# A change to a kernel

A Trainium2 kernel in raw Bass. Each change is traced through the code before it is run; then its result is given, and at the end why.

## The inputs

From the reference program:

~~~python
kernel_name = 'mk_decoder_preln_d1_seqx_r8_14d6cb'
~~~

The reference program's inputs, by name, type and shape:

~~~text
x: float32 [8, 128, 256]
ctx_2048: float32 [8, 128, 256]
L0_attn_W_dq: float32 [256, 128]
L0_attn_W_uq: float32 [128, 224]
L0_attn_W_qr: float32 [128, 32]
L0_attn_W_dkv: float32 [256, 170]
L0_attn_W_ukv: float32 [170, 480]
L0_attn_W_kr: float32 [256, 32]
L0_attn_W_o: float32 [256, 256]
L0_attn_q_ln_w: float32 [128]
L0_attn_q_ln_b: float32 [128]
L0_attn_kv_ln_w: float32 [170]
L0_attn_kv_ln_b: float32 [170]
L0_xattn_Wh: float32 [2, 128, 128]
L0_xattn_wg_w: float32 [256, 256]
L0_xattn_wo_w: float32 [256, 256]
L0_xattn_gn_gamma: float32 [256]
L0_xattn_gn_beta: float32 [256]
L0_ffn_gate_w: float32 [16, 256]
L0_ffn_w_gate_up: float32 [16, 256, 352]
L0_ffn_w_down: float32 [16, 176, 256]
L0_ffn_shared_gate_up: float32 [256, 704]
L0_ffn_shared_down: float32 [352, 256]
~~~

## The kernel

This version passes the check below. Parts that the changes do not touch are left out, as marked.

~~~python
import numpy as np
import concourse.bass as bass
from concourse import mybir
from contextlib import ExitStack
T = 128
B = 8
D = 256
KD = D // 128
H, DH = 16, 16
HN = 14
NOPE = HN * DH
ROPE = (H - HN) * DH
QP = D // 2
KP = 2 * D // 3
KPH = KP // 2
MW = QP + KP + 2 * ROPE
QW = D + ROPE
CH = 4
NC = H // CH
HD = 128
XH = D // HD
E = 16
I = 176
IH = I // 2
SI = 2 * I
SLOTS = 2 * B * T
# ... lines 27 to 32 stand in the diff
EARLY = 6
C_ID, C_ROPE, C_HEAD, C_DECAY = 0, 128, 128 + 4 * DH, 128 + 4 * DH + 8
C_IOTA = C_DECAY + XH * T
C_N = C_IOTA + E
R_THR, R_LOW, R_BLK, R_SLOT, R_TOK, R_DUMMY = (int(v) for v in np.cumsum([0, B, E * E, BLOCKS, T, 2 * B]))
R_N = R_DUMMY + BLOCKS
def constants():
# ... lines 40 to 42 left out
    freqs = (1.0 / 10000.0 ** (np.arange(0, DH, 2, dtype=np.float32) / DH)).astype(np.float32)
    ang = p.astype(np.float32)[:, None] * freqs[None, :]
    cos, sin = np.cos(ang), np.sin(ang)
    c[:, C_ROPE:C_ROPE + 4 * DH] = np.concatenate([cos, cos, cos, cos, -sin, sin, -sin, sin], 1)
    c[:, C_HEAD:C_HEAD + 8] = p[:, None] // DH == np.arange(8)[None, :]
# ... lines 48 to 54 left out
def routing_constants():
# ... lines 56 to 58 left out
    c[:, R_LOW:R_LOW + E * E] = (np.arange(E)[None, :] < np.arange(E)[:, None]).reshape(1, -1)
# ... lines 60 to 65 left out
def bf16_constants():
    p = np.arange(128)
    c = np.concatenate([np.where(p[None, :] <= p[:, None], 0.0, MASKED), p[:, None] < p[None, :]], 1)
    return c.astype(mybir.dt.np(mybir.dt.bfloat16))
def decoder_layer(nc, x, ctx_in, table, table_b, table_r, w_m, w_q, w_kv, w_out, ln_q, ln_kv, wh, wg, wo, gn,
# ... lines 71 to 74 left out
    with ctx:
        def sb(name, shape, dt=f32):
            return ctx.enter_context(nc.sbuf_tensor(name, shape, dt))
        def sem(name):
            return ctx.enter_context(nc.semaphore(name))
# ... lines 80 to 82 left out
        wm_s = sb("wm_s", [128, KD, MW])
        idf = tab[:, C_ID:C_ID + 128]
# ... lines 85 to 90 left out
        wkv_s = sb("wkv_s", [KPH, 2, NOPE + D])
# ... lines 92 to 106 left out
        cv_s = sb("cv_s", [128, B, XH, HD])
        kbd = sb("kbd", [128, 2, 2, 8, T])
        xh = sb("xh", [128, 2, D])
        xT = sb("xT", [128, 2, KD, T])
        lat = sb("lat", [128, 2, QP + KP])
# ... lines 112 to 130 stand in the diff
        ve = sb("ve", [128, 2, 2, 1])
        rs = sb("rs", [128, 2, 2, 1])
        agp = sb("agp", [128, 2, 2, 2, 2])
        vep = sb("vep", [128, 2, 2, 2])
        rsp = sb("rsp", [128, 2, 2, 2])
# ... lines 136 to 140 left out
        bank = [ctx.enter_context(nc.psum_tensor(f"bank{i}", [128, 512], f32)) for i in range(8)]
        NX = 3
        XPARTS = [(0, 1), (1, 3), (3, 8)]
        ld_x = [sem(f"ld_x{i}") for i in range(NX)]
        (ld_table, ld_table_b, ld_w_m, ld_w_q, ld_w_kv, ld_ln, ld_w_out, ld_ctx0, ld_ctx1, ld_wh,
         ld_wg_wo, ld_gate, ld_shared, ld_gate_up, ld_down) = [sem(n) for n in (
            "ld_table ld_table_b ld_w_m ld_w_q ld_w_kv ld_ln ld_w_out ld_ctx0 ld_ctx1 ld_wh ld_wg_wo ld_gate "
            "ld_shared ld_gate_up ld_down").split()]
        ld_table_r, ld_identity = sem("ld_table_r"), sem("ld_identity")
# ... lines 150 to 171 stand in the diff
            "dve_decayed pe_mix dve_mix_var pool_mix_rstd dve_mix_normed pe_mix_T act_mix_T pool_gated "
            "pe_cross_out dve_x2_var pool_x2_rstd dve_ffn_in pe_ffn_in_T act_ffn_in_T pe_logits").split()]
        act_x2, pe_shared_up = sem("act_x2"), sem("pe_shared_up")
        (dve_logits, act_router_exp, dve_top2, pe_counts, dve_block_experts) = [sem(n) for n in (
            "dve_logits act_router_exp dve_top2 pe_counts dve_block_experts").split()]
        dve_slot_hot, pe_slot_table, dve_rows, dma_ffn_in = [sem(n) for n in "dve_slot_hot pe_slot_table dve_rows dma_ffn_in".split()]
        (pe_shared_gate, act_shared_silu, dve_shared_hidden, pe_shared_T, act_shared_T, pe_shared_down,
         dve_shared_added) = [sem(n) for n in (
            "pe_shared_gate act_shared_silu dve_shared_hidden pe_shared_T act_shared_T pe_shared_down "
            "dve_shared_added").split()]
        dma_gathered = [sem(f"dma_gathered{i}") for i in range(RB)]
        dma_scattered = [sem(f"dma_scattered{i}") for i in range(RB)]
        (pe_block_T, dve_block_T, pe_expert_up, act_expert_silu, dve_hidden, pe_hidden_T, act_hidden_T,
         pe_expert_down, dve_expert_out) = [sem(n) for n in (
            "pe_block_T dve_block_T pe_expert_up act_expert_silu dve_hidden pe_hidden_T act_hidden_T "
            "pe_expert_down dve_expert_out").split()]
        dma_token_outputs = [sem(f"dma_token_outputs{i}") for i in range(B)]
        dve_first_sum, dve_second_sum, dma_out = sem("dve_first_sum"), sem("dve_second_sum"), sem("dma_out")
# ... lines 190 to 195 left out
        ptr = [prT[:].rearrange("p r h t -> p (r h t)"), 0]
        qtr = [qkT[:].rearrange("p r h t -> p (r h t)"), 0]
        qkr = [qk[:].rearrange("p r t -> p (r t)"), 0]
# ... lines 199 to 201 left out
        yT = [xT, bxT]
        zT = [oT, prr[0][:, 0:KD * 2 * T].rearrange("p (k b t) -> p k b t", k=KD, b=2)]
# ... lines 204 to 234 left out
        yg = [half.rearrange("p (r k d) -> p r k d", r=B // 2, k=2) for half in
# ... lines 236 to 246 left out
        def _(sp):
# ... lines 248 to 258 left out
            sp.dma_start(wkv_s[:], w_kv.rearrange("(k p) n -> p k n", p=KPH)).then_inc(ld_w_kv, 16)
# ... lines 260 to 263 left out
            sp.dma_start(wout_s[:], w_out.rearrange("(k p) n -> p k n", p=128)).then_inc(ld_w_out, 16)
# ... lines 265 to 279 left out
            sp.wait_ge(pe_scores, NC * B)
# ... lines 281 to 287 left out
                sp.wait_ge(dma_scattered[r], 16 * len(range(r, BLOCKS, RB)))
            for t in range(B):
                sp.dma_start(yg[t],
                             expert_out[0:SLOTS, :].rearrange("(k b p) d -> b p k d", k=2, b=B)[t]).then_inc(dma_token_outputs[t], 16)
            sp.wait_ge(dma_out, 16 * B)
# ... lines 293 to 299 stand in the diff
                nc.gpsimd.tensor_tensor(rs[:, kind, b % 2, :], ve[:, kind, b % 2, :], halfpow[:, 0:1],
                                        ALU.pow).then_inc(done, 1)
            def rsqrt_latent(b):
                pool.wait_ge(dve_latents_var, b + 1)
                nc.gpsimd.tensor_tensor(rs2[:, b % 2, :], ve2[:, b % 2, :], halfpow[:], ALU.pow).then_inc(pool_latents_rstd, 1)
            def expand(b, g):
                pool.wait_ge(act_qk_T, b + 1)
                if b >= 2:
                    pool.wait_ge(pe_scores, NC * (b - 2) + 2 * (g + 1))
                nc.gpsimd.tensor_tensor(
# ... lines 310 to 319 stand in the diff
                    rsqrt_latent(i + 2)
                if tiles(i + 1):
                    expand(i + 1, 0)
                if 0 < i + 3 < B:
                    rsqrt(LX, i + 3, dve_x_var, pool_x_rstd)
                if tiles(i + 1):
                    expand(i + 1, 1)
            def rsqrt_pair(kind, q, ready, done):
                pool.wait_ge(ready, q + 1)
                nc.gpsimd.tensor_tensor(rsp[:, kind, q % 2, :], vep[:, kind, q % 2, :], halfpow[:], ALU.pow).then_inc(done, 1)
            def gate_mix(q):
# ... lines 331 to 334 left out
                nc.gpsimd.tensor_tensor(zT[q % 2][:], qx_s[:, 2 * q:2 * q + 2, 0:KD, :].rearrange("p b k t -> p k b t"),
                                        yT[q % 2][:], ALU.mult).then_inc(pool_gated, 1)
# ... lines 337 to 349 left out
            for f in range(2):
                last = nc.gpsimd.tensor_tensor(
                    num_b[:, f].rearrange("p (k t) b -> p k t b", k=2), num.rearrange("p (k t) b -> p k t b", k=2),
                    tabr[:, R_TOK + f * B:R_TOK + (f + 1) * B].unsqueeze(1).unsqueeze(3).to_broadcast([128, 2, B, BLOCKS]),
                    ALU.mult)
# ... lines 355 to 370 left out
        def _(pe):
            mm, tr = nc.tensor.matmul, nc.tensor.transpose
            def front_transpose(b):
                pe.wait_ge(dve_x_normed, b + 1)
                if b >= 5:
                    pe.wait_ge(act_cross_queries, b - 4)
                for k in range(KD):
                    last = tr(bank[5][:, k * T:(k + 1) * T], xh[:, b % 2, k * 128:(k + 1) * 128], idf)
                last.then_inc(pe_x_T, 1)
            def front_project(b):
                pe.wait_ge(act_x_T, b + 1)
                if b >= 1:
                    pe.wait_ge(dve_queries, b)
                for k in range(KD):
                    last = mm(bank[4][:, 0:MW], xT[:, b % 2, k, :], wm_s[:, k, :], start=k == 0, stop=k == KD - 1)
                last.then_inc(pe_latents, 1)
            def latent_transpose(b):
                pe.wait_ge(dve_latents_normed, b + 1)
                tr(bank[4][:, 0:T], lat[:, b % 2, 0:QP], idf)
                for k in range(2):
                    last = tr(bank[4][0:KPH, (k + 1) * T:(k + 2) * T],
                              lat[:, b % 2, QP + k * KPH:QP + (k + 1) * KPH], idf)
# ... lines 393 to 400 stand in the diff
                mm(bank[4][:, 0:QW], cqT[:, b % 2, :], wq_s[:], start=True, stop=True).then_inc(pe_queries, 1)
            def qk_transpose(b):
                pe.wait_ge(dve_queries, b + 1)
                pe.wait_ge(act_keys_values, b + 1)
                pe.wait_ge(act_x_T, min(b + 2, B))
                for k in range(4):
                    last = tr(bank[5][:, k * T:(k + 1) * T], qk[:, b % 2, k * 128:(k + 1) * 128], idf)
                last.then_inc(pe_qk_T, 1)
            def scores(n):
                b, c = n // NC, n % NC
                g = c // 2
                if c == 0:
                    pe.wait_ge(act_qk_T, b + 1)
                if c % 2 == 0:
                    pe.wait_ge(pool_keys_spread, 2 * b + g + 1)
                if n >= 2:
                    pe.wait_ge(dve_masked, n - 1)
                h0 = (c % 2) * CH
                o = bank[n % 2][:].rearrange("p (h k) -> p h k", h=CH)
                mm(o, qkT[:, b % 2, g, :], kbd[:, b % 2, g, h0:h0 + CH, :], start=True, stop=True).then_inc(pe_scores, 1)
            def prob_transpose(n):
                pe.wait_ge(act_exp, n + 1)
                if n >= 1:
                    pe.wait_ge(act_probs_T, n)
                for h in range(CH):
                    last = tr(bank[2][:, h * T:(h + 1) * T], pr_s[:, n % 2, h, :], idf)
                last.then_inc(pe_probs_T, 1)
            def weigh_values(n):
                b, c = n // NC, n % NC
# ... lines 430 to 454 stand in the diff
            def cross_transpose(b):
                pe.wait_ge(dve_x1_normed, b + 1)
                for k in range(KD):
                    last = tr(out_bank(b)[:, k * T:(k + 1) * T], xb[:, b % 2, k * 128:(k + 1) * 128], idf)
                last.then_inc(pe_x1_T, 1)
            def cross_queries(b):
                pe.wait_ge(act_x1_T, b + 1)
                pe.wait_ge(act_qk_T, min(b + 4, B))
                if b == B - 1:
                    pe.wait_ge(dve_masked, NC * B)
                for h in range(XH):
                    last = mm(bank[5 if b < B - 1 else 1][:, h * T:(h + 1) * T], wh_s[:, h, :], qx_s[:, b, XH + h, :],
                              start=True, stop=True)
                last.then_inc(pe_cross_queries, 1)
            def cross_scores(b):
                pe.wait_ge(act_cross_queries, b + 1)
                for h in range(XH):
                    last = mm(bank[7][:, h * T:(h + 1) * T], ck_s[:, h, b, :], qx_s[:, b, h, :],
                              start=b == 0 and h == 0, stop=b == B - 1, skip_group_check=True)
                last.then_inc(pe_cross_scores, 1)
            def ctx_part(g, step):
                if step == 0:
                    pe.wait_ge((ld_ctx0, ld_ctx1)[g], 16)
                    for h in range(XH):
                        for j in range(4):
                            last = tr(bank[6 + h][:, j * T:(j + 1) * T], cs[:, 4 * g + j, h * HD:(h + 1) * HD], idf)
                        last.then_inc(pe_ctx_T, 1)
                if step == 1:
                    pe.wait_ge(ld_wh, 16)
                    for h in range(XH):
# ... lines 485 to 487 left out
                        mm(bank[h][:], wh_s[:, h, :], cT[:, h, :, :], start=True, stop=True).then_inc(pe_ctx_keys, 1)
                if step == 2:
                    pe.wait_ge(act_ctx_keys, XH * (g + 1))
                    for j in range(4):
                        for h in range(XH):
                            last = mm(bank[1 + j // 2][:, (j % 2) * D + h * HD:(j % 2) * D + (h + 1) * HD],
# ... lines 494 to 496 left out
            def gates(q, m):
                if q < 2 and m == 0:
                    pe.wait_ge(act_gates, 1) if q else pe.wait_ge(dve_queries, B)
                if q == 3 and m == 0:
                    pe.wait_ge(act_cross_queries, B - 1)
                for k in range(KD):
                    last = mm(bank[gate_bank[q]][:, 2 * m * T:2 * (m + 1) * T], wg_s[:, k, m * 128:(m + 1) * 128],
# ... lines 504 to 506 left out
            def cross_residual(q):
                if q == 0:
                    pe.wait_ge(act_x1_T, B - 1)
                if q >= 2:
                    pe.wait_ge(act_x2, q - 1)
                mm(bank[cross_bank[q % 2]][:], idf, x1_s[:, 2 * q:2 * q + 2, :].rearrange("p b d -> p (b d)"),
                   start=True, stop=False, skip_group_check=True)
            tiles = lambda b: 0 <= b < B
            def attention(n):
                if 0 <= n < NC * B:
                    scores(n)
                if 0 <= n - 2 < NC * B:
                    prob_transpose(n - 2)
                if 0 <= n - 3 < NC * B:
# ... lines 521 to 541 left out
            for i in range(B):
# ... lines 543 to 545 left out
                attention(NC * i)
                if tiles(i + 1):
                    keys_values(i + 1)
                if tiles(i + 2):
                    front_transpose(i + 2)
                if i == 0:
                    pe.wait_ge(act_ctx_values, 4)
                attention(NC * i + 1)
                if tiles(i - 2):
                    out_project(i - 2)
# ... lines 556 to 561 stand in the diff
                    cross_transpose(i - 2)
                if tiles(i - 3):
                    cross_scores(i - 3)
                if i == B - 2:
                    gates(0, 0)
                attention(NC * i + 3)
                if i == B - 2:
# ... lines 569 to 576 stand in the diff
                    cross_queries(i - 2)
            out_project(B - 2)
# ... lines 579 to 588 stand in the diff
            gates(2, 0)
            gates(2, 1)
            cross_transpose(B - 1)
            cross_queries(B - 1)
            gates(3, 0)
            cross_scores(B - 1)
            cross_residual(0)
            def cross_mix(q):
                pe.wait_ge(dve_decayed, 1)
                o = bank[mix_bank[q]][:].rearrange("p (b h e) -> p b h e", b=2, h=XH)
                for h in range(XH):
                    last = mm(o[:, :, h, :], aT[:, h, :], cv_s[:, 2 * q:2 * q + 2, h, :],
                              start=h == 0, stop=h == XH - 1, skip_group_check=True)
                last.then_inc(pe_mix, 1)
            def mix_transpose(q):
                pe.wait_ge(dve_mix_normed, q + 1)
                pe.wait_ge(act_mix_T, q) if q else pe.wait_ge(act_gates, 3)
                for b in range(2):
                    for k in range(KD):
                        last = tr(bank[2][:, (2 * k + b) * T:(2 * k + b + 1) * T],
                                  yh[q % 2][:, b, k * 128:(k + 1) * 128], idf)
                last.then_inc(pe_mix_T, 1)
            def cross_out(q):
                pe.wait_ge(pool_gated, q + 1)
                for b in range(2):
                    for k in range(KD):
                        last = mm(bank[cross_bank[q % 2]][:, b * D:(b + 1) * D], zT[q % 2][:, k, b, :], wo_s[:, k, :],
                                  start=False, stop=b == 1 and k == KD - 1, skip_group_check=True)
                last.then_inc(pe_cross_out, 1)
            def ffn_transpose(q):
# ... lines 619 to 621 left out
                for b in range(2):
                    for k in range(KD):
                        last = tr(bank[4][:, (2 * k + b) * T:(2 * k + b + 1) * T],
                                  x1_s[:, 2 * q + b, k * 128:(k + 1) * 128], idf)
                last.then_inc(pe_ffn_in_T, 1)
            def router(q):
                pe.wait_ge(act_ffn_in_T, q + 1)
                for b in (2 * q, 2 * q + 1):
                    for k in range(KD):
                        last = mm(bank[5][:, b * E:(b + 1) * E], xfT[:, k, b, :], gate_s[:, k, :],
                                  start=k == 0, stop=k == KD - 1)
                last.then_inc(pe_logits, 1)
            def shared_gate(b):
                pe.wait_ge(act_ffn_in_T, b // 2 + 1)
                pe.wait_ge(dve_shared_hidden, b - 1) if b >= 2 else pe.wait_ge(act_x2, (b + 1) * PAIRS // 2)
                for k in range(KD):
                    last = mm(bank[shared_bank[b % 2][0]][:, 0:SI], xfT[:, k, b, :], sgu_s[:, k, 0:SI],
                              start=k == 0, stop=k == KD - 1)
                last.then_inc(pe_shared_gate, 1)
            def shared_up(b):
                for k in range(KD):
                    last = mm(bank[shared_bank[b % 2][1]][:, 0:SI], xfT[:, k, b, :], sgu_s[:, k, SI:2 * SI],
                              start=k == 0, stop=k == KD - 1)
                last.then_inc(pe_shared_up, 1)
            def shared_transpose(b):
                pe.wait_ge(dve_shared_hidden, b + 1)
                pe.wait_ge(act_shared_T, b) if b else pe.wait_ge(act_ffn_in_T, PAIRS)
                for k in range(3):
                    r = min(128, SI - k * 128)
                    last = tr(bank[4][0:r, k * T:(k + 1) * T], sh[:, b % 2, k * 128:k * 128 + r], idf)
                last.then_inc(pe_shared_T, 1)
            def shared_down(b):
# ... lines 654 to 656 left out
                for k in range(3):
                    r = min(128, SI - k * 128)
                    last = mm(bank[0][:, 0:D], shT[0:r, b % 2, k, :], sdn_s[0:r, k, :], start=k == 0, stop=k == 2)
                last.then_inc(pe_shared_down, 1)
            def count_pairs():
# ... lines 662 to 664 left out
                for t in range(B - 1):
                    mm(rank[:, (t + 1) * E:].rearrange("p (t e) -> p t e", e=E), onesb[:],
                       mb[:, t:t + 1, :].to_broadcast([128, B - 1 - t, E]), start=t == 0, stop=False,
                       skip_group_check=True)
                mm(rank, trib, mb[:].rearrange("p t e -> p (t e)"), start=False, stop=True, skip_group_check=True)
# ... lines 670 to 714 left out
            def step(i, j, nth):
                par = j % 2
# ... lines 717 to 796 left out
                shared_down(b)
        @block.scalar
        def _(act):
            copy = lambda o, i: nc.scalar.activation(o, i, ACT.Copy)
            def exps(n):
# ... lines 802 to 810 stand in the diff
                if b >= 2:
                    act.wait_ge(pe_qk_T, b - 1)
# ... lines 813 to 824 stand in the diff
                    act.wait_ge(pe_latents, b - 1)
                copy(xT[:, b % 2, :, :].rearrange("p k t -> p (k t)"), bank[5][:, 0:D]).then_inc(act_x_T, 1)
            def qkT_out(b):
                act.wait_ge(pe_qk_T, b + 1)
                if b >= 2:
                    act.wait_ge(pe_scores, NC * (b - 1))
                    act.wait_ge(pool_keys_spread, 2 * (b - 1))
                copy(qkT[:, b % 2, :, :].rearrange("p k t -> p (k t)"), bank[5][:, 0:4 * T]).then_inc(act_qk_T, 1)
            def prT_out(n):
                act.wait_ge(pe_probs_T, n + 1)
                if n >= 2:
                    act.wait_ge(pe_weighed, n - 1)
                copy(prT[:, n % 2, :, :].rearrange("p k t -> p (k t)"), bank[2][:]).then_inc(act_probs_T, 1)
            def x1T_out(b):
                act.wait_ge(pe_x1_T, b + 1)
                copy(qx_s[:, b, XH:XH + KD, :].rearrange("p k t -> p (k t)"),
                     bank[3 if b < B - 1 else 0][:, 0:D]).then_inc(act_x1_T, 1)
            def queries_out(b):
                act.wait_ge(pe_cross_queries, b + 1)
                copy(qx_s[:, b, 0:XH, :].rearrange("p k t -> p (k t)"),
                     bank[5 if b < B - 1 else 1][:, 0:XH * T]).then_inc(act_cross_queries, 1)
            def gates_out(q):
                act.wait_ge(pe_gates, q + 1)
                act.wait_ge(pe_cross_scores, 2 * (q + 1))
                nc.scalar.activation(qx_s[:, 2 * q:2 * q + 2, 0:KD, :], bank[gate_bank[q]][:].rearrange("p (k b t) -> p b k t", k=KD, b=2),
                                     ACT.Relu).then_inc(act_gates, 1)
            def latents_out(b):
# ... lines 852 to 854 left out
                nc.scalar.activation(cqT[:, b % 2, :], bank[4][:, 0:T], ACT.Identity, scale=lnq_s[:, 0:1], bias=lnq_s[:, 1:2])
                for k in range(2):
                    last = nc.scalar.activation(ckvT[:, b % 2, k, :], bank[4][0:KPH, (k + 1) * T:(k + 2) * T],
                                                ACT.Identity, scale=lnkv_s[:, k, 0:1], bias=lnkv_s[:, k, 1:2])
                last.then_inc(act_latents, 1)
            def ctx_out(g, step):
                if step == 0:
                    for h in range(XH):
# ... lines 863 to 865 left out
                        copy(cT[:, h, :, :].rearrange("p j t -> p (j t)"), bank[6 + h][:]).then_inc(act_ctx_T, 1)
                if step == 1:
                    for h in range(XH):
                        act.wait_ge(pe_ctx_keys, XH * g + h + 1)
                        copy(ck_s[:, h, 4 * g:4 * g + 4, :].rearrange("p j t -> p (j t)"), bank[h][:]).then_inc(act_ctx_keys, 1)
                if step == 2:
                    for j in range(2):
                        act.wait_ge(pe_ctx_values, 2 * g + j + 1)
                        copy(cv_s[:, 4 * g + 2 * j:4 * g + 2 * j + 2, :, :].rearrange("p j h t -> p (j h t)"),
                             bank[1 + j][:]).then_inc(act_ctx_values, 1)
            tiles = lambda b: 0 <= b < B
            def attention(n):
                if 0 <= n - 2 < NC * B:
                    prT_out(n - 2)
                if 0 <= n < NC * B:
# ... lines 881 to 894 left out
            for i in range(B):
                attention(NC * i)
                if tiles(i + 1):
                    kv_out(i + 1)
                if tiles(i + 2):
# ... lines 900 to 913 stand in the diff
                if i == B - 2:
                    gates_out(0)
                if tiles(i - 2):
                    queries_out(i - 2)
            attention(NC * B)
# ... lines 919 to 925 stand in the diff
            queries_out(B - 1)
            gates_out(3)
            def yT_out(q):
                act.wait_ge(pe_mix_T, q + 1)
                if q >= 2:
                    act.wait_ge(pool_gated, q - 1)
                for k in range(KD):
                    last = nc.scalar.activation(yT[q % 2][:, k, :, :].rearrange("p b t -> p (b t)"),
                                                bank[2][:, 2 * k * T:2 * (k + 1) * T],
                                                ACT.Identity, scale=gn_s[:, k, 0:1], bias=gn_s[:, k, 1:2])
                last.then_inc(act_mix_T, 1)
            def xfT_out(q):
                act.wait_ge(pe_ffn_in_T, q + 1)
                copy(xfT[:, :, 2 * q:2 * q + 2, :], bank[4][:].rearrange("p (k b t) -> p k b t", k=KD, b=2)).then_inc(act_ffn_in_T, 1)
            def x2_out(q):
                act.wait_ge(pe_cross_out, q + 1)
                copy(x_s[:, 2 * q:2 * q + 2, :].rearrange("p b d -> p (b d)"), bank[cross_bank[q % 2]][:]).then_inc(act_x2, 1)
# ... lines 943 to 947 left out
            def shT_out(b):
# ... lines 949 to 951 left out
                copy(shT[:, b % 2, 0:2, :].rearrange("p k t -> p (k t)"), bank[4][:, 0:2 * T])
                copy(shT[0:SI - 256, b % 2, 2, :], bank[4][0:SI - 256, 2 * T:3 * T]).then_inc(act_shared_T, 1)
# ... lines 954 to 975 left out
            def silu(i, par, first=False):
# ... lines 977 to 979 left out
                nc.scalar.activation(bs[:, par, :], bank[2 + par][:, 0:I], ACT.Silu).then_inc(act_expert_silu, 1)
            def hT_out(i, par, first=False):
# ... lines 982 to 984 left out
                copy(bhT[:, par, :, :].rearrange("p k t -> p (k t)"), bank[1][0:IH, 0:2 * T]).then_inc(act_hidden_T, 1)
# ... lines 986 to 1005 left out
        def _(dve):
            V = nc.vector
            count = [0]
            def link(ins):
                count[0] += 1
                ins.then_inc(chain, 1)
                dve.wait_ge(chain, count[0])
            def variance(kind, b, src, eps, done):
                link(V.bn_stats(st[:, 0, :], src))
                link(V.bn_aggr(ag[:, kind, b % 2, :], st[:, 0, :]))
                V.tensor_scalar_add(ve[:, kind, b % 2, :], ag[:, kind, b % 2, 1:2], eps).then_inc(done, 1)
            def normalize(kind, b, o, src):
                return V.tensor_scalar(o, src, ag[:, kind, b % 2, 0:1], rs[:, kind, b % 2, :], ALU.subtract, ALU.mult)
# ... lines 1019 to 1021 left out
            def x_normalize(b):
                dve.wait_ge(pool_x_rstd, b + 1)
# ... lines 1024 to 1026 left out
            def mask_max(n):
                s = bank[n % 2][:].rearrange("p (h k) -> p h k", h=CH)
                dve.wait_ge(pe_scores, n + 1)
                if n >= 2:
                    dve.wait_ge(act_exp, n - 1)
                V.scalar_tensor_tensor(sc_s[:, n % 2, :, :], s, DH ** -0.5, maskb.unsqueeze(1).to_broadcast([128, CH, T]),
# ... lines 1033 to 1040 stand in the diff
                dve.wait_ge(pe_queries, b + 1)
# ... lines 1042 to 1048 stand in the diff
                link(V.bn_stats(st[:, 1, :], bank[4][:, QP:QP + KP]))
                V.bn_aggr(ag2[:, b % 2, 0, :], st[:, 0, :])
                link(V.bn_aggr(ag2[:, b % 2, 1, :], st[:, 1, :]))
                V.tensor_scalar_add(ve2[:, b % 2, :], ag2[:, b % 2, :, 1], LN_EPS).then_inc(dve_latents_var, 1)
            def latent_normalize(b):
                if b >= 2:
                    dve.wait_ge(pe_latents_T, b - 1)
                    dve.wait_ge(pe_qk_T, b - 1)
                dve.wait_ge(pool_latents_rstd, b + 1)
# ... lines 1058 to 1072 stand in the diff
                dve.wait_ge(dve_x1, b + 1)
                variance(LX1, b, x1_s[:, b, :], LN_EPS, dve_x1_var)
            def x1_normalize(b):
                dve.wait_ge(pool_x1_rstd, b + 1)
                if b >= 2:
                    dve.wait_ge(pe_x1_T, b - 1)
                normalize(LX1, b, xb[:, b % 2, :], x1_s[:, b, :]).then_inc(dve_x1_normed, 1)
# ... lines 1080 to 1084 left out
            tiles = lambda b: 0 <= b < B
            def chunk(n):
                if 0 <= n < NC * B:
                    mask_max(n)
            for i in range(-2, B):
# ... lines 1090 to 1095 stand in the diff
                if tiles(i - 2):
                    residual_attention(i - 2)
                    x1_normalize(i - 2)
                chunk(NC * i + 2)
                if tiles(i + 2):
                    latent_variance(i + 2)
                if tiles(i - 1):
                    out_normalize(i - 1)
                if tiles(i + 2):
                    latent_normalize(i + 2)
# ... lines 1106 to 1111 stand in the diff
            residual_attention(B - 1)
            x1_normalize(B - 1)
            dve.wait_ge(pe_cross_scores, B)
            link(V.tensor_tensor(atmp, bank[7][:, 0:XH * T].rearrange("p (h t) -> p h t", h=XH),
                                 tab[:, C_DECAY:C_DECAY + XH * T].rearrange("p (h t) -> p h t", h=XH), ALU.mult))
            link(V.scalar_tensor_tensor(aT, atmp, -1.0, atmp, ALU.mult, ALU.max))
            V.tensor_scalar_max(aT, aT, 1.0).then_inc(dve_decayed, 1)
            def variance_pair(kind, q, src, eps, done):
                V.bn_stats(st[:, 0, :], src[:, 0, :])
                link(V.bn_stats(st[:, 1, :], src[:, 1, :]))
                V.bn_aggr(agp[:, kind, q % 2, 0, :], st[:, 0, :])
                link(V.bn_aggr(agp[:, kind, q % 2, 1, :], st[:, 1, :]))
                V.tensor_scalar_add(vep[:, kind, q % 2, :], agp[:, kind, q % 2, :, 1], eps).then_inc(done, 1)
            def normalize_pair(kind, q, o, src):
                for b in range(2):
                    last = V.tensor_scalar(o[:, b, :], src[:, b, :], agp[:, kind, q % 2, b, 0:1],
                                           rsp[:, kind, q % 2, b:b + 1], ALU.subtract, ALU.mult)
# ... lines 1129 to 1148 left out
            def shared_mul(b):
# ... lines 1150 to 1153 left out
                V.tensor_tensor(sh[:, b % 2, :], bank[shared_bank[b % 2][1]][:, 0:SI], sg[:, b % 2, :],
                                ALU.mult).then_inc(dve_shared_hidden, 1)
# ... lines 1156 to 1174 left out
            iota = tab[:, C_IOTA:C_IOTA + E].unsqueeze(1).to_broadcast([128, B, E])
            wide = lambda s: s.unsqueeze(2).to_broadcast([128, B, E])
# ... lines 1177 to 1180 left out
            link(V.reduce_max(s8[:, 4, :], logits, AX.X))
            V.tensor_tensor(lg, logits, wide(s8[:, 4, :]), ALU.subtract).then_inc(dve_logits, 1)
            dve.wait_ge(act_router_exp, 1)
            link(V.reduce_sum(s8[:, 5, :], ex, AX.X))
            link(V.reciprocal(s8[:, 6, :], s8[:, 5, :]))
            link(V.tensor_tensor(prob, ex, wide(s8[:, 6, :]), ALU.mult))
            def best(k):
                link(V.reduce_max(top_w[k], prob, AX.X))
                link(V.tensor_tensor(t128[:, 0], prob, wide(top_w[k]), ALU.is_lt))
                link(V.scalar_tensor_tensor(t128[:, 1], t128[:, 0], float(E), iota, ALU.mult, ALU.add))
                link(V.tensor_reduce(top_i[k], t128[:, 1], op=ALU.min, axis=AX.X))
                link(V.tensor_tensor(oh[:, k], iota, wide(top_i[k]), ALU.is_equal))
# ... lines 1193 to 1216 left out
            link(V.tensor_single_scalar(posi[:, 2, :], posi[:, 0, :], T.bit_length() - 1, op=ALU.logical_shift_right))
            link(V.tensor_copy(posf[:, 1:3, :], posi[:, 1:3, :]))
            shared_mul(3)
            shared_add(2)
            V.tensor_tensor(num, tabr[:, R_BLK:R_BLK + BLOCKS].unsqueeze(1).to_broadcast([128, 2 * B, BLOCKS]),
                                 posf[:, 2, :].unsqueeze(2).to_broadcast([128, 2 * B, BLOCKS]), ALU.is_equal).then_inc(dve_block_hot, 1)
            V.tensor_tensor(hot, tabr[:, R_SLOT:R_SLOT + T].unsqueeze(1).to_broadcast([128, 2 * B, T]),
                            posf[:, 1, :].unsqueeze(2).to_broadcast([128, 2 * B, T]), ALU.is_equal).then_inc(dve_slot_hot, 1)
            shared_mul(4)
            shared_add(3)
            link(V.tensor_tensor(bcmp, nb[0:1, 1, :].unsqueeze(1).to_broadcast([1, BLOCKS, E]),
                                 tabr[0:1, R_BLK:R_BLK + BLOCKS].unsqueeze(2).to_broadcast([1, BLOCKS, E]), ALU.is_le))
            link(V.reduce_sum(be[:, 0, :], bcmp, AX.X))
# ... lines 1230 to 1232 left out
            link(V.tensor_copy(ids[:, 0, :], second_n))
            link(V.tensor_tensor(ids[:, 1, :], best_n, ids[:, 0, :], ALU.add))
            link(V.tensor_scalar(ids[:, 2, :], ids[:, 0, :], 0.0, float(B * T), ALU.is_gt, ALU.mult))
            V.tensor_scalar(idx[:, 0, :], ids[:, 1, :], -1.0, 0.0, ALU.add, ALU.max)
            link(V.scalar_tensor_tensor(ids[:, 3, :], ids[:, 1, :], 0.0, tabr[:, R_DUMMY:R_DUMMY + BLOCKS],
                                        ALU.is_equal, ALU.mult))
            link(V.tensor_tensor(ids[:, 3, :], ids[:, 3, :], ids[:, 2, :], ALU.add))
# ... lines 1240 to 1243 left out
            def bT_out(i, par, first=False):
# ... lines 1245 to 1247 left out
                V.tensor_copy(bxT[:, par, :, :].rearrange("p k t -> p (k t)"), bank[6 + par][:, 0:D]).then_inc(dve_block_T, 1)
            def h_mul(i, par, first=False):
# ... lines 1250 to 1252 left out
                V.tensor_tensor(bh[:, par, :], bank[2 + par][:, I:2 * I], bs[:, par, :], ALU.mult).then_inc(dve_hidden, 1)
            def y_out(i, par, slot, nth):
# ... lines 1255 to 1257 left out
                V.tensor_copy(by[:, slot, :], bank[4 + par][:, 0:D]).then_inc(dve_expert_out, 1)
# ... lines 1259 to 1282 left out
            for t in range(0, B, 2):
# ... lines 1284 to 1288 left out
                for k in range(2):
                    for u in (t, t + 1):
                        dve.wait_ge(dve_first_sum, u + 1) if k else dve.wait_ge(dma_token_outputs[u], 16)
                        V.scalar_tensor_tensor(x_s[:, u, :], yg[u][:, k, :], top_w[k][:, u:u + 1], x_s[:, u, :],
                                               ALU.mult, ALU.add).then_inc(dve_second_sum if k else dve_first_sum, 1)
def kernel(**inputs):
    import numpy as _np
    import concourse.bacc as _bacc
# ... lines 1297 to 1302 stand in the diff
    arrays = {
        "x": g["x"],
        "ctx_in": g["ctx_2048"],
        "table": constants(),
        "table_b": bf16_constants(),
# ... lines 1308 to 1315 stand in the diff
        "wg": g["L0_xattn_wg_w"],
        "wo": g["L0_xattn_wo_w"],
        "gn": _np.stack([g["L0_xattn_gn_gamma"], g["L0_xattn_gn_beta"]], 1),
        "gate": g["L0_ffn_gate_w"].T,
# ... lines 1320 to 1326 left out
    for name, v in arrays.items():
        v = _np.ascontiguousarray(v)
        feed[f"in_{name}"] = v
        args.append(nc.dram_tensor(f"in_{name}", v.shape, _mybir.dt.from_np(v.dtype), kind="ExternalInput").ap())
# ... lines 1331 to 1334 left out
~~~

## The check

Each version is built for the chip and then run in the instruction-level simulator with its race detector on. The run must end, and the outputs must be finite and agree with the reference within bounds. A version can fail by a data race, a semaphore race, a deadlock, NaN or inf, wrong values, a read of memory that it has not written, or a refusal by the build. The simulator fills memory that was never written with NaN and refuses most reads of bytes that still belong to an earlier tile.

## Change 1, to the kernel above

~~~diff
--- before.py
+++ after.py
@@ -27,6 +27,7 @@
 BLOCKS = (SLOTS + E * (T - 1)) // T
 LN_EPS, GN_EPS = 1e-5, 1e-3
 MASKED = -1e30
+VB = 8 * 2 * DH + DH
 DUMMY = SLOTS
 RB = 4
 PAIRS = B // 2
@@ -112,19 +113,21 @@
         cqT = sb("cqT", [128, 2, T])
         ckvT = sb("ckvT", [KPH, 2, 2, T])
         qk = sb("qk", [128, 2, 2 * D])
-        rope_t = sb("rope_t", [128, 2, 2, 2 * ROPE])
-        v_s = sb("v_s", [128, 3, H, DH + 1])
+        rope_t = sb("rope_t", [128, 2, 2 * ROPE])
+        v_s = sb("v_s", [128, 3, 2, VB])
         qkT = sb("qkT", [128, 2, 4, T])
         mx = sb("mx", [128, 2, CH])
         sc_s = sb("sc_s", [128, 2, CH, T])
         pr_s = sb("pr_s", [128, 2, CH, T])
         prT = sb("prT", [128, 2, CH, T])
         rden = sb("rden", [128, 2, H])
-        o_s = sb("o_s", [128, 2, D])
+        den = sb("den", [128, 2, H])
         oT = sb("oT", [128, 2, KD, T])
         xb = sb("xb", [128, 2, D])
         bxT = sb("bxT", [128, 2, KD, T])
         cs = qx_s[:].rearrange("p b k t -> p (b k t)")[:, 0:B * D].rearrange("p (b d) -> p b d", b=B)
+        rdx = bxT[:, 1].rearrange("p k t -> p (k t)")
+        rdT = bxT[:, 0].rearrange("p k t -> p (k t)")
         cT = pr_s[:].rearrange("p r h t -> p (r h t)").rearrange("p (h j t) -> p h j t", h=XH, j=4)
         st = sb("st", [128, 2, 6])
         ag = sb("ag", [128, 2, 2, 2])
@@ -150,22 +153,22 @@
         dve_block_hot, pool_block_numbers = sem("dve_block_hot"), sem("pool_block_numbers")
         set_ones, set_pool = sem("set_ones"), sem("set_pool")
         (pe_x_T, pe_latents, pe_latents_T, pe_keys_values, pe_queries, pe_qk_T, pe_scores, pe_probs_T,
-         pe_weighed, pe_attn_T, pe_attn_out, pe_x1_T, pe_cross_queries, pe_cross_scores) = [sem(n) for n in (
+         pe_weighed, pe_rden_T, pe_attn_out, pe_x1_T, pe_cross_queries, pe_cross_scores) = [sem(n) for n in (
             "pe_x_T pe_latents pe_latents_T pe_keys_values pe_queries pe_qk_T pe_scores pe_probs_T pe_weighed "
-            "pe_attn_T pe_attn_out pe_x1_T pe_cross_queries pe_cross_scores").split()]
+            "pe_rden_T pe_attn_out pe_x1_T pe_cross_queries pe_cross_scores").split()]
         pe_gates, act_gates = sem("pe_gates"), sem("act_gates")
         pe_ctx_T, pe_ctx_keys, pe_ctx_values = sem("pe_ctx_T"), sem("pe_ctx_keys"), sem("pe_ctx_values")
         chain = sem("chain")
         (dve_x_var, dve_x_normed, dve_queries, dve_masked, dve_row_max, dve_x1, dve_x1_var,
-         dve_x1_normed, dve_latents_var, dve_latents_normed, dve_attn_normed) = [sem(n) for n in (
+         dve_x1_normed, dve_latents_var, dve_latents_normed, dve_attn_normed, dve_rden) = [sem(n) for n in (
             "dve_x_var dve_x_normed dve_queries dve_masked dve_row_max dve_x1 dve_x1_var dve_x1_normed "
-            "dve_latents_var dve_latents_normed dve_attn_normed").split()]
-        (act_exp, act_keys_values, act_attn_T, act_x_T, act_qk_T, act_probs_T, act_x1_T,
+            "dve_latents_var dve_latents_normed dve_attn_normed dve_rden").split()]
+        (act_exp, act_keys_values, act_rden_T, act_x_T, act_qk_T, act_probs_T, act_x1_T,
          act_cross_queries, act_latents, act_ctx_T, act_ctx_keys, act_ctx_values) = [sem(n) for n in (
-            "act_exp act_keys_values act_attn_T act_x_T act_qk_T act_probs_T act_x1_T act_cross_queries "
+            "act_exp act_keys_values act_rden_T act_x_T act_qk_T act_probs_T act_x1_T act_cross_queries "
             "act_latents act_ctx_T act_ctx_keys act_ctx_values").split()]
-        (pool_x_rstd, pool_latents_rstd, pool_x1_rstd, pool_keys_spread) = [sem(n) for n in (
-            "pool_x_rstd pool_latents_rstd pool_x1_rstd pool_keys_spread").split()]
+        (pool_x_rstd, pool_latents_rstd, pool_x1_rstd, pool_keys_spread, pool_rden_spread) = [sem(n) for n in (
+            "pool_x_rstd pool_latents_rstd pool_x1_rstd pool_keys_spread pool_rden_spread").split()]
         (dve_decayed, pe_mix, dve_mix_var, pool_mix_rstd, dve_mix_normed, pe_mix_T, act_mix_T,
          pool_gated, pe_cross_out, dve_x2_var, pool_x2_rstd, dve_ffn_in, pe_ffn_in_T, act_ffn_in_T,
          pe_logits) = [sem(n) for n in (
@@ -293,7 +296,7 @@
         @block.gpsimd
         def _(pool):
             nc.gpsimd.memset(halfpow[:], -0.5).then_inc(set_pool, 1)
-            nc.gpsimd.memset(v_s[:, :, :, DH:DH + 1], 1.0).then_inc(set_pool, 1)
+            nc.gpsimd.memset(v_s[:], 0.0).then_inc(set_pool, 1)
             pool.wait_ge(set_pool, 2)
             def rsqrt(kind, b, ready, done):
                 pool.wait_ge(ready, b + 1)
@@ -310,10 +313,18 @@
                     kbd[:, b % 2, g, :, :],
                     qkT[:, b % 2, 2 + g, :].unsqueeze(1).to_broadcast([128, 8, T]),
                     tab[:, C_HEAD:C_HEAD + 8].unsqueeze(2).to_broadcast([128, 8, T]), ALU.mult).then_inc(pool_keys_spread, 1)
+            def spread_rden(b):
+                pool.wait_ge(dve_rden, b + 1)
+                if b >= 1:
+                    pool.wait_ge(pe_rden_T, b)
+                nc.gpsimd.tensor_copy(rdx.rearrange("p (h d) -> p h d", h=H),
+                                      rden[:, b % 2, :].unsqueeze(2).to_broadcast([128, H, DH])).then_inc(pool_rden_spread, 1)
             rsqrt(LX, 0, dve_x_var, pool_x_rstd)
             pool.wait_ge(ld_table, 16)
             tiles = lambda b: 0 <= b < B
             for i in range(-2, B + 2):
+                if tiles(i - 1):
+                    spread_rden(i - 1)
                 if tiles(i - 2):
                     rsqrt(LX1, i - 2, dve_x1_var, pool_x1_rstd)
                 if tiles(i + 2):
@@ -393,8 +404,8 @@
                 last.then_inc(pe_latents_T, 1)
             def keys_values(b):
                 pe.wait_ge(act_latents, b + 1)
-                if b >= 3:
-                    pe.wait_ge(act_attn_T, b - 2)
+                if b >= 4:
+                    pe.wait_ge(act_x1_T, b - 3)
                 for k in range(2):
                     last = mm(bank[3][:, 0:NOPE + D], ckvT[:, b % 2, k, :], wkv_s[:, k, :], start=k == 0, stop=k == 1)
                 last.then_inc(pe_keys_values, 1)
@@ -430,25 +441,29 @@
                 pe.wait_ge(act_probs_T, n + 1)
                 if c == 0 and b >= 1:
                     pe.wait_ge(dve_attn_normed, b)
+                half, par = c // 2, c % 2
                 for h in range(CH):
-                    hh = c * CH + h
-                    last = mm(bank[6][:, hh * (DH + 1):(hh + 1) * (DH + 1)], prT[:, n % 2, h, :],
-                              v_s[:, b % 3, hh, :], start=True, stop=True)
+                    v0 = (4 * half + h) * 2 * DH
+                    v0 = VB - DH + v0 if par else v0
+                    last = mm(bank[6][2 * DH * h:2 * DH * (h + 1), half * T:(half + 1) * T],
+                              v_s[:, b % 3].rearrange("p a n -> p (a n)")[:, v0:v0 + 2 * DH], prT[:, n % 2, h, :],
+                              start=c == 0, stop=c == NC - 1, skip_group_check=True)
                 last.then_inc(pe_weighed, 1)
             def out_bank(b):
                 return bank[3] if b < B - 1 else bank[0]
-            def out_transpose(b):
+            def rden_transpose(b):
+                pe.wait_ge(pool_rden_spread, b + 1)
+                for k in range(KD):
+                    last = tr(bank[6][:, (KD + k) * T:(KD + k + 1) * T],
+                              rdx[:, k * T:(k + 1) * T], idf)
+                last.then_inc(pe_rden_T, 1)
+            def out_project(b):
                 pe.wait_ge(dve_attn_normed, b + 1)
+                pe.wait_ge(act_keys_values, min(b + 4, B))
                 if 1 <= b < B - 1:
                     pe.wait_ge(act_x1_T, b)
                 if b == B - 1:
                     pe.wait_ge(dve_masked, NC * B)
-                for k in range(KD):
-                    last = tr(out_bank(b)[:, k * T:(k + 1) * T], o_s[:, b % 2, k * 128:(k + 1) * 128], idf)
-                last.then_inc(pe_attn_T, 1)
-            def out_project(b):
-                pe.wait_ge(act_attn_T, b + 1)
-                pe.wait_ge(act_keys_values, min(b + 4, B))
                 for k in range(KD):
                     last = mm(out_bank(b)[:, 0:D], oT[:, b % 2, k, :], wout_s[:, k, :], start=k == 0, stop=k == KD - 1)
                 last.then_inc(pe_attn_out, 1)
@@ -556,6 +571,8 @@
                 if tiles(i + 2):
                     front_project(i + 2)
                 attention(NC * i + 2)
+                if tiles(i - 1):
+                    rden_transpose(i - 1)
                 if tiles(i + 1):
                     qk_transpose(i + 1)
                 if tiles(i - 2):
@@ -569,8 +586,6 @@
                     gates(0, 1)
                 if i == B - 1:
                     gates(1, 0)
-                if tiles(i - 1):
-                    out_transpose(i - 1)
                 if tiles(i + 2):
                     latent_transpose(i + 2)
                 if tiles(i - 2):
@@ -579,10 +594,10 @@
             attention(NC * B)
             attention(NC * B + 1)
             attention(NC * B + 2)
+            rden_transpose(B - 1)
             cross_scores(B - 3)
             cross_transpose(B - 2)
             gates(1, 1)
-            out_transpose(B - 1)
             cross_queries(B - 2)
             out_project(B - 1)
             cross_scores(B - 2)
@@ -802,9 +817,12 @@
                 act.wait_ge(dve_row_max, n + 1)
                 if n >= 2:
                     act.wait_ge(pe_probs_T, n - 1)
+                if n >= 2 * NC and n % NC == 0:
+                    act.wait_ge(dve_rden, n // NC - 1)
                 for h in range(CH):
+                    d0 = n % NC // 2 * 8 + 2 * h + n % 2
                     last = nc.scalar.activation(pr_s[:, n % 2, h, :], sc_s[:, n % 2, h, :], ACT.Exp,
-                                                bias=mx[:, n % 2, h:h + 1])
+                                                bias=mx[:, n % 2, h:h + 1], accum_out=den[:, n // NC % 2, d0:d0 + 1])
                 last.then_inc(act_exp, 1)
             def kv_out(b):
                 act.wait_ge(pe_keys_values, b + 1)
@@ -813,12 +831,13 @@
                 if b >= 3:
                     act.wait_ge(pe_weighed, NC * (b - 2))
                 copy(qk[:, b % 2, D:D + NOPE], bank[3][:, 0:NOPE])
-                copy(v_s[:, b % 3, :, 0:DH], bank[3][:, NOPE:NOPE + D].rearrange("p (h d) -> p h d", h=H)).then_inc(act_keys_values, 1)
-            def ot_out(b):
-                act.wait_ge(pe_attn_T, b + 1)
-                if b >= 2:
-                    act.wait_ge(pe_attn_out, b - 1)
-                copy(oT[:, b % 2, :, :].rearrange("p k t -> p (k t)"), bank[3 if b < B - 1 else 0][:, 0:D]).then_inc(act_attn_T, 1)
+                copy(v_s[:, b % 3, :, 0:VB - DH].rearrange("p a (h e) -> p a h e", h=8)[:, :, :, 0:DH],
+                     bank[3][:, NOPE:NOPE + D].rearrange("p (a h d) -> p a h d", a=2, h=8)).then_inc(act_keys_values, 1)
+            def rdT_out(b):
+                act.wait_ge(pe_rden_T, b + 1)
+                if b >= 1:
+                    act.wait_ge(dve_attn_normed, b)
+                copy(rdT, bank[6][:, KD * T:2 * KD * T]).then_inc(act_rden_T, 1)
             def xT_out(b):
                 act.wait_ge(pe_x_T, b + 1)
                 if b >= 2:
@@ -900,14 +919,14 @@
                     xT_out(i + 2)
                 attention(NC * i + 1)
                 attention(NC * i + 2)
+                if tiles(i - 1):
+                    rdT_out(i - 1)
                 if tiles(i + 1):
                     qkT_out(i + 1)
                 if tiles(i - 2):
                     x1T_out(i - 2)
                 if i >= 0:
                     prT_out(NC * i + 1)
-                if tiles(i - 1):
-                    ot_out(i - 1)
                 if tiles(i + 2):
                     latents_out(i + 2)
                 exps(NC * i + 3)
@@ -919,7 +938,7 @@
             attention(NC * B + 1)
             x1T_out(B - 2)
             gates_out(1)
-            ot_out(B - 1)
+            rdT_out(B - 1)
             queries_out(B - 2)
             gates_out(2)
             x1T_out(B - 1)
@@ -1033,8 +1052,8 @@
                                        ALU.mult, ALU.add).then_inc(dve_masked, 1)
                 dve.wait_ge(dve_masked, n + 1)
                 V.tensor_reduce(mx[:, n % 2, :], sc_s[:, n % 2, :, :], op=ALU.max, axis=AX.X, negate=True).then_inc(dve_row_max, 1)
-            def rope(par, which, src, dst, done):
-                t = rope_t[:, par, which, :]
+            def rope(which, src, dst, done):
+                t = rope_t[:, which, :]
                 link(V.tensor_tensor(t, src, tab[:, C_ROPE:C_ROPE + 2 * ROPE], ALU.mult))
                 V.tensor_tensor(dst, t[:, 0:ROPE], t[:, ROPE:2 * ROPE], ALU.add).then_inc(done, 1)
             def q_out(b):
@@ -1042,7 +1061,7 @@
                 if b >= 2:
                     dve.wait_ge(pe_qk_T, b - 1)
                 link(V.tensor_copy(qk[:, b % 2, 0:NOPE], bank[4][:, 0:NOPE]))
-                rope(b % 2, 0, bank[4][:, NOPE:NOPE + 2 * ROPE], qk[:, b % 2, NOPE:D], dve_queries)
+                rope(0, bank[4][:, NOPE:NOPE + 2 * ROPE], qk[:, b % 2, NOPE:D], dve_queries)
             def latent_variance(b):
                 dve.wait_ge(pe_latents, b + 1)
                 V.bn_stats(st[:, 0, :], bank[4][:, 0:QP])
@@ -1058,15 +1077,18 @@
                 for j, (lo, hi) in enumerate(((0, QP), (QP, QP + KP))):
                     V.tensor_scalar(lat[:, b % 2, lo:hi], bank[4][:, lo:hi], ag2[:, b % 2, j, 0:1],
                                     rs2[:, b % 2, j:j + 1], ALU.subtract, ALU.mult)
-                rope(b % 2, 1, bank[4][:, QP + KP:MW], qk[:, b % 2, D + NOPE:2 * D], dve_latents_normed)
+                rope(1, bank[4][:, QP + KP:MW], qk[:, b % 2, D + NOPE:2 * D], dve_latents_normed)
+            def denominators(b):
+                dve.wait_ge(act_exp, NC * (b + 1))
+                if b >= 2:
+                    dve.wait_ge(pool_rden_spread, b - 1)
+                V.reciprocal(rden[:, b % 2, :], den[:, b % 2, :]).then_inc(dve_rden, 1)
             def out_normalize(b):
-                o = bank[6][:, 0:H * (DH + 1)].rearrange("p (h d) -> p h d", h=H)
                 dve.wait_ge(pe_weighed, NC * (b + 1))
-                link(V.reciprocal(rden[:, b % 2, :], o[:, :, DH]))
+                dve.wait_ge(act_rden_T, b + 1)
                 if b >= 2:
-                    dve.wait_ge(pe_attn_T, b - 1)
-                V.tensor_tensor(o_s[:, b % 2, :].rearrange("p (h d) -> p h d", h=H), o[:, :, 0:DH],
-                                rden[:, b % 2, :].unsqueeze(2).to_broadcast([128, H, DH]), ALU.mult).then_inc(dve_attn_normed, 1)
+                    dve.wait_ge(pe_attn_out, b - 1)
+                V.tensor_tensor(oT[:, b % 2, :, :].rearrange("p k t -> p (k t)"), bank[6][:, 0:D], rdT, ALU.mult).then_inc(dve_attn_normed, 1)
             def residual_attention(b):
                 dve.wait_ge(pe_attn_out, b + 1)
                 V.tensor_tensor(x1_s[:, b, :], bank[3 if b < B - 1 else 0][:, 0:D], x_s[:, b, :], ALU.add).then_inc(dve_x1, 1)
@@ -1090,6 +1112,8 @@
                 chunk(NC * i)
                 if 0 < i + 2 < B:
                     x_normalize(i + 2)
+                if tiles(i - 1):
+                    denominators(i - 1)
                 if tiles(i + 1):
                     q_out(i + 1)
                 chunk(NC * i + 1)
@@ -1106,6 +1130,7 @@
                 chunk(NC * i + 3)
                 if 0 < i + 3 < B:
                     x_variance(i + 3)
+            denominators(B - 1)
             residual_attention(B - 2)
             x1_normalize(B - 2)
             out_normalize(B - 1)
@@ -1297,6 +1322,9 @@
     from concourse import mybir as _mybir
     from concourse.bass_utils import run_bass_kernel_spmd as _run
     g = {k: _np.asarray(v) for k, v in inputs.items()}
+    def by_quadrant(w):
+        lead = w.shape[0]
+        return w.reshape(lead, 2, 2, CH, DH)
     def swapped(w):
         return w.reshape(w.shape[0], -1, 2, DH // 2)[:, :, ::-1, :].reshape(w.shape)
     a = "L0_attn_"
@@ -1308,8 +1336,9 @@
         "table_r": routing_constants(),
         "w_m": _np.concatenate([g[a + "W_dq"], g[a + "W_dkv"], g[a + "W_kr"], swapped(g[a + "W_kr"])], 1),
         "w_q": _np.concatenate([g[a + "W_uq"], g[a + "W_qr"], swapped(g[a + "W_qr"])], 1),
-        "w_kv": g[a + "W_ukv"],
-        "w_out": g[a + "W_o"].T,
+        "w_kv": _np.concatenate([g[a + "W_ukv"][:, :NOPE],
+                                 by_quadrant(g[a + "W_ukv"][:, NOPE:]).transpose(0, 2, 1, 3, 4).reshape(KP, D)], 1),
+        "w_out": by_quadrant(g[a + "W_o"]).transpose(1, 3, 2, 4, 0).reshape(D, D),
         "ln_q": _np.stack([g[a + "q_ln_w"], g[a + "q_ln_b"]], 1),
         "ln_kv": _np.stack([g[a + "kv_ln_w"], g[a + "kv_ln_b"]], 1),
         "wh": g["L0_xattn_Wh"],
~~~

### Trace

1. The hunks in order.
 - `VB` = 8*32+16 = 272 is new.
 - `rope_t` loses its parity axis, `v_s` becomes [128,3,2,272], `o_s` goes and `den` comes. `rdx`/`rdT` alias `bxT[:,1]`/`bxT[:,0]`.
 - `pe_attn_T`/`act_attn_T` become `pe_rden_T`/`act_rden_T`. `dve_rden` and `pool_rden_spread` are new.
 - Pool zeroes all of `v_s` and gains `spread_rden`.
 - `keys_values` waits on `act_x1_T` from b=4. `weigh_values` writes bank 6 transposed, at partitions 32h and columns half*T.
 - `rden_transpose` replaces `out_transpose`, and `out_project` inherits its waits.
 - `exps` gains `accum_out`. `kv_out` writes the new layout, and `rdT_out` replaces `ot_out`.
 - DVE gets the single `rope_t`, `denominators`, and an `out_normalize` that writes `oT`.
 - The columns of `w_kv` and the rows of `w_out` are permuted.

2. Layout of V. `kv_out` fills `[0:DH]` of each 32-wide slot, so slot s of parity a starts at flat 272a+32s.
 - Parity 0 reads v0=32(4*half+h): 16 values, then 16 zeros.
 - Parity 1 reads 256+v0. For v0=0 that is 256..287, the tail zeros of a=0 and then the values at 272. For half=1, h=3 it is 480..511, where 496 is slot 7 of a=1. The last 32 of 544 are not needed.
 - All gaps come from `memset(v_s[:], 0.0)`, and `kv_out` never touches them.

3. Head mapping. The original head is (2*half+par)*4+h, and `by_quadrant` gives axes (half, par, h, d).
 - For V, transpose(0,2,1,3,4) gives column par*128+(4*half+h)*16+d, which is what the `"p (a h d)"` view takes.
 - The output row is 32h+16par+d in column block half. `w_out` after transpose(1,3,2,4,0) has row 128half+32h+16par+d. They agree.
 - `d0` = (n%4//2)*8+2h+n%2 expands by 16 in `rdx` to 128half+32h+16par+d. For n=7, h=3, d0=15 and the rows are 240..255. They agree.

4. Does the whole-tensor memset race with `kv_out(0)`? Pool runs `pool.wait_ge(set_pool, 2)` before any rsqrt. `kv_out(0)` needs `pe_keys_values`, then `act_latents`, `pe_latents_T`, `dve_latents_normed` and `pool_latents_rstd`, so it comes after the memset. For slot reuse at b=3, `pe_weighed` ≥ 4 means tile 0 is done. That closes it.

5. Accumulation bits in bank 6. `start=c==0` is set for half 0 only, so does c=2 accumulate on stale data?
 - The Trainium skill's PSUM page says a first matmul clears the whole 2 KiB bank over the quadrants it writes. Each h owns one quadrant (M=32 at 32h), so c=0 clears columns 128..255 too and c=2 overwrites there.
 - c=1 and c=3 then add, with their zero rows leaving the other parity intact.
 - The clear for h=1 does not reach quadrant 0.

6. Can `rden_transpose` disturb an open group? PE iteration i runs `weigh_values(4i-1)` (c=3) in `attention(NC * i + 2)`, then `rden_transpose(i-1)`, and `weigh_values(4i)` (c=0) only in `attention(NC * i + 3)`. It falls between groups. It clears or sets bits but not the data in columns 0..255, and the next c=0 clears the bits again. In the tail it follows `weigh_values(31)`.

7. Bank 6 collisions.
 - ACT reads columns 256..511 after `pe_rden_T`. DVE reads 0..255 after `act_rden_T`. PE returns only after `dve_attn_normed` ≥ b at c==0. The three accesses run one at a time.
 - Prologue context work in bank 6 ends before n=3 through `act_ctx_values, 4`.
 - Start partitions 0/32/64/96 are column-tile positions that the skill's TensorE page allows.

8. Bank 3 with the changed waits.
 - At i=3, `keys_values(4)` waits `act_x1_T` ≥ 1, so x1T_out(0) has read the bank. At i=2, `keys_values(3)` precedes out_project(0), the first other use.
 - `out_project(0)` waits `act_keys_values` ≥ 4, so kv_out(3) is done. `out_project(3)` (i=5) waits `act_x1_T` ≥ 3 and `act_keys_values` ≥ 7. `out_project(7)` uses bank 0 after `dve_masked` ≥ 32.
 - The DVE read of the bank precedes `cross_transpose` through `dve_x1_normed`.

9. Reuse of the new buffers.
 - `den`: exps(8) waits `dve_rden` ≥ 1, the reader of parity 0. The write of tile b is complete at `act_exp` ≥ 4(b+1).
 - `rden`: denominators(2) waits `pool_rden_spread` ≥ 1.
 - `rdx`: spread_rden(b) waits `pe_rden_T` ≥ b.
 - `rdT`: rdT_out(b) waits `dve_attn_normed` ≥ b.
 - `oT`: out_normalize(2) waits `pe_attn_out` ≥ 1.
 - Later users of `bxT`: yT_out(1) waits `pe_mix_T` ≥ 2, which follows DVE and PE work issued after out_normalize(7) and rden_transpose(7). `zT[0]` on `oT` follows through the same PE chain. Further aliases in lines 204 to 234 are left out.

10. Single `rope_t`. q_out(b+1) rewrites `t` after `pe_queries` ≥ b+2. PE passes front_project(b+1) only on `dve_queries` ≥ b+1, the last reader's signal. The latent rope is ordered likewise by latent_transpose(b) before `pe_latents` ≥ b+2. RAW is held by `link`.

11. Deadlock, middle trip i=3.
 - DVE denominators(2) needs act_exp 12; exps(11) is at the end of ACT iteration 2. Pool spread_rden(2) needs dve_rden 3 and pe_rden_T 2 (PE iteration 2).
 - PE rden_transpose(2) comes after attention(14), which needs exps(12) and prT_out(12). ACT exps(14) needs chunk(14), which needs residual_attention(1), out_project(1) and kv_out(4), all earlier in their streams.
 - x1_normalize(1) needs Pool's rsqrt after spread_rden(2), and DVE denominators is earlier than it.
 - rdT_out(2) follows, then out_normalize(2), then `weigh_values(12)` with dve_attn_normed 3. PE's qk_transpose and cross_transpose in between need only earlier DVE and ACT work. No cycle appears.

12. Deadlock, tail.
 - denominators(7) needs act_exp 32 from the loop. Pool at i=8 runs spread_rden(7), then rsqrt for tile 6, so x1_normalize(6) proceeds.
 - PE runs rden_transpose(7), cross_scores(5), cross_transpose(6), gates(1,1). ACT runs x1T_out(6), gates_out(1), rdT_out(7). DVE out_normalize(7) then releases out_project(7), and queries_out(6) serves cross_scores(6). It drains.

13. Legality and space.
 - out_normalize has one PSUM input. Pool touches only SBUF. `kv_out` has three free dims. bank 3 columns 224..479 fit.
 - `accum_out` is an ACT output into SBUF. Whether it overwrites `den` is not printed; the skill describes a sum along the free dim, read as a fresh sum per instruction.
 - Space: v_s +3264, o_s -2048, rope_t -512, den +128, net +832 bytes per partition. The total cannot be formed, and the growth is small.

14. No fault is found. The riskiest new access is the unstarted c=2 matmul into bank 6 beside the reciprocal transpose; `start=c==0` together with the PE order in step 6 closes it. Residual risk lies in the left-out aliases and the space total. The forecast is a pass.

Verdict before the run: it passes the check (chance of passing: 82 in 100).

### Result

The version passed the check. It also gave the right result on a Trainium2 chip.

## Why change 1 passed

A near version deadlocked:

~~~text
DeadlockException: Deadlock detected!
simulate(): machine quiescent with 30 timeline(s) still parked — deadlock:
  Core 0: DVE waits for PL, PL waits for DVE.
  The program has branches, so an instruction said to be still to come may never run.
  Core 0: DVE is stuck at I-3179 (EventSemaphore, just before kernel.py:1037): pool_x1_rstd (Sem170) is 6 and must be >= 7. PL I-228 (TensorTensor, kernel.py:303) would add 1,
~~~

From that version to this one:

~~~diff
--- before.py
+++ after.py
@@ -1131,7 +1131,7 @@
                 if 0 < i + 3 < B:
                     x_variance(i + 3)
+            denominators(B - 1)
             residual_attention(B - 2)
             x1_normalize(B - 2)
-            denominators(B - 1)
             out_normalize(B - 1)
             residual_attention(B - 1)
~~~

The weakest place is the drain after the last tile. Pool's program order in its trip i = 8 is `spread_rden(i - 1)` for tile 7, which waits `dve_rden` ≥ 8, and only then `rsqrt(LX1, i - 2, ...)` for tile 6, the seventh increment of `pool_x1_rstd`. DVE's `x1_normalize(B - 2)` waits for that seventh increment. The passing version puts `denominators(B - 1)` before `residual_attention(B - 2)` and `x1_normalize(B - 2)`. It needs only `act_exp` ≥ 32 and `pool_rden_spread` ≥ 6, both reachable by then, so Pool is released.

The near version calls `denominators(B - 1)` after `x1_normalize(B - 2)`. DVE then waits for Pool's rsqrt while Pool waits for `dve_rden` 8, which stands behind DVE's wait. The message shows this: `pool_x1_rstd` "is 6 and must be >= 7", "DVE waits for PL, PL waits for DVE". It does not print Pool's own wait; by the code it is likely `dve_rden` ≥ 8 in `spread_rden(7)`. The deciding rule comes from the code: each engine's stream meets its waits in program order, so a signal must not stand behind a wait that depends on it.

The trace in hindsight. The forecast was right. Step 12 decided it: "Pool at i=8 runs spread_rden(7), then rsqrt for tile 6, so x1_normalize(6) proceeds". That is the cycle the near version closes, though the step does not say that `denominators(B - 1)` must come first on DVE.

Step 11 has one false item: "attention(14), which needs exps(12) and prT_out(12)". `prob_transpose(12)` and `weigh_values(11)` both wait `act_probs_T` ≥ 12, which `prT_out(11)` supplies; the conclusion stands.

Steps 9 and 14 left the aliases open, step 13 the space total and whether `accum_out` overwrites `den`. The build, the simulator and the chip result settle these for this version.

To carry over. When a handoff is added at the head of another engine's loop body, trace the drain trips too: the new producer in the hand-written tail must be issued before any wait that the other engine serves only after that handoff.
